# A change to a kernel

A Trainium2 kernel in raw Bass. Each change is traced through the code before it is run; then its result is given, and at the end why.

## The inputs

From the reference program:

~~~python
kernel_name = 'mk_adaln_d1_jaxref_r8_92bda3'
~~~

The reference program's inputs, by name, type and shape:

~~~text
L0_attn_x: float32 [4, 1024, 128]
L0_attn_Wq: float32 [128, 128]
L0_attn_Wk: float32 [128, 128]
L0_attn_Wv: float32 [128, 128]
L0_attn_Wo: float32 [128, 128]
L0_ffn_rw1: float32 [128, 128]
L0_ffn_rb1: float32 [128]
L0_ffn_rw2: float32 [128, 8]
L0_ffn_rb2: float32 [8]
L0_ffn_we1: float32 [8, 128, 512]
L0_ffn_be1: float32 [8, 512]
L0_ffn_we2: float32 [8, 512, 128]
L0_ffn_be2: float32 [8, 128]
L0_c: float32 [4, 128]
L0_wmod: float32 [128, 768]
~~~

## The kernel

This version passes the check below. Parts that the changes do not touch are left out, as marked.

~~~python
from contextlib import ExitStack
import concourse.bass as bass
import concourse.mybir as mybir
import numpy as np
F32 = mybir.dt.float32
BF16 = mybir.dt.bfloat16
I32 = mybir.dt.int32
ALU = mybir.AluOpType
ACT = mybir.ActivationFunctionType
AX = mybir.AxisListType
P = 128
B, S, D = 4, 1024, 128
HEADS, HD = 16, 8
NE, HID = 8, 512
NT = S // P
GH = 4
GROUPS = HEADS // GH
NG = B * GROUPS
GF = GH * HD
EPS = 1e-5
BANK = 512
TERMS = ((0, 0), (0, 1), (1, 0), (1, 1), (0, 2), (2, 0))
TERM_ROWS = len(TERMS) * HD
SCORE_ROWS = TERM_ROWS + 3
ROW_TILE = P // 2
# ... lines 26 to 33 left out
SETS = 3
ROUTE_BANKS = 2
HC = HID // P
EARLY = B - 1
ROOM = (EARLY * S // P, S // P)
TILES = (EARLY * 2 * S // P + NE - 1, 2 * S // P + NE - 1)
FIRST_ROOM = (0, NE * ROOM[0] + 1)
SLOT_TILES = FIRST_ROOM[1] + NE * ROOM[1] + 1
ALL_TILES = sum(TILES)
SLOT_W = D + 1
WRING = 4
# ... lines 45 to 50 left out
PAD = 4
ROUTE = ("ctx0", "ctx1", "proj0", "proj1", "turn0", "turn1", "router0", "router1", "logits0", "logits1", "counts")
class Count:
    def __init__(self):
        self.seen = 0
    def at(self, n):
        self.seen = max(self.seen, n)
        return n
    def more(self, n=1):
        return self.at(self.seen + n)
    def back(self, n=None):
        n = self.seen if n is None else n
        self.seen -= n
        return -n
def build(nc, t):
    with ExitStack() as ctx:
        def sb(name, shape, dt=F32):
            return ctx.enter_context(nc.sbuf_tensor(name, shape, dt))
        def scratch(name, shape, dt):
            return nc.dram_tensor(name, shape, dt, kind="Internal").ap()
        k = {
            "q_terms": scratch("q_terms", [len(TERMS), NG, 2, HD, 2, S], BF16),
            "k_terms": scratch("k_terms", [len(TERMS), NG, 2, HD, 2, S], BF16),
            "slots": scratch("slots", [SLOT_TILES * P, SLOT_W], F32),
            "y_rows": scratch("y_rows", [YRING + 2 * B * S, D], F32),
            "x": sb("x_sb", [P, B, NT, D]),
            "mod": sb("mod", [P, B, 6, D]),
            "ident": sb("ident", [P, P]),
            "ident16": sb("ident16", [P, P], BF16),
            "rsqrt_exp": sb("rsqrt_exp", [P, NT]),
            "wo": sb("wo", [P, D]), "rw1": sb("rw1", [P, D]), "rw2": sb("rw2", [P, NE]),
            "rb1": sb("rb1", [P, 1]), "rb2": sb("rb2", [P, NE]),
            "before": sb("before", [P, P]),
            "v": sb("v", [P, NG, NT, GF]),
            "ctx": sb("ctx", [P, 2, NT, D]),
            "w_all": sb("w_all", [P, NE, W_END]),
            "w_down": sb("w_down", [P, NE, HC, D]),
            "weights_in": ctx.enter_context(nc.semaphore("weights_in")),
        }
        k["routing"] = routing(nc, ctx, k)
        with ExitStack() as operands:
            for name in ("q_set", "k_set"):
                k[name] = [operands.enter_context(nc.sbuf_tensor(f"{name}{i}", [P, 2, S], BF16)) for i in range(SETS)]
            k["v_grp"] = [operands.enter_context(nc.sbuf_tensor(f"v_grp{i}", [P, NT, GH, 32], F32))
                          for i in range(2)]
            k["set_in"] = [operands.enter_context(nc.semaphore(f"set_in{i}")) for i in range(SETS)]
            k["zero_rows"] = operands.enter_context(nc.sbuf_tensor("zero_rows", [P, CLEAR * SLOT_W], F32))
            k["slots_cleared"] = operands.enter_context(nc.semaphore("slots_cleared"))
            k["parts"] = [operands.enter_context(nc.sbuf_tensor(f"parts{i}", [P, 3, S], BF16)) for i in range(2)]
            for name in ("parts_ready", "parts_stored"):
                k[name] = operands.enter_context(nc.semaphore(name))
            prepare(nc, t, k)
# ... lines 103 to 108 stand in the diff
        for r in range(2):
            row = ROW_TILE * r
            sp.dma_start(dst[row:row + TERM_ROWS, :, :],
                         src[:, group, r].rearrange("t f u n -> t f (u n)")).then_inc(k["set_in"][i], 16)
# ... lines 113 to 122 stand in the diff
            return ctx.enter_context(nc.sbuf_tensor(name, shape, dt))
# ... lines 124 to 140 stand in the diff
        h_t = sb("h_t1", [P, S])
        rot = [sb(f"rot{i}", [P, S]) for i in range(2)]
        rest = [sb(f"rest{i}", [P, S]) for i in range(2)]
# ... lines 144 to 375 stand in the diff
def turned_in(s):
    return s // NT - 1 if s % NT == 0 and s else None
ROUTE_AT = dict(zip(ROUTE, (0, 2, 5, 8, 24, 26, 29, 31, 34, 36, 45)))
def route_time(s):
    b, n = divmod(s - 4, GROUPS * STEPS)
    return b - 1, n
def beside(s):
    found = []
    if (g := negated_in(s)) is not None:
        found.append(("negated", g))
    if (chunk := turned_in(s)) is not None:
        found.append(("turned", chunk))
    b, n = route_time(s)
    if 0 <= b < EARLY:
        found += [(what, b) for what in ROUTE if ROUTE_AT[what] == n]
    return found
def score_slots():
    order = [("negated", 0)] + [(0, place) for place in range(GH)] + [(1, 0)]
# ... lines 394 to 400 left out
    return {what: n for n, what in enumerate(order)}
# ... lines 402 to 405 left out
def split_in(s):
    last = units(s)[1]
    return last // UNITS if last is not None and last % UNITS == UNITS - 1 else None
def attend(nc, t, k):
    with ExitStack() as ctx:
        def sb(name, shape, dt=F32):
            return ctx.enter_context(nc.sbuf_tensor(name, shape, dt))
        def psum(name, shape, dt=F32):
            return ctx.enter_context(nc.psum_tensor(name, shape, dt))
        def sem(name):
            return ctx.enter_context(nc.semaphore(name))
        q_set, k_set, set_in, v_grp = (k[name] for name in ("q_set", "k_set", "set_in", "v_grp"))
        probs = sb("probs", [P, RING, GH, BANK])
# ... lines 419 to 423 left out
        ctx_t = [sb(f"ctx_t{i}", [P, BANK]) for i in range(2)]
        turned = [sb(f"turned{i}", [P, BANK]) for i in range(2)]
        inv_sum = [sb(f"inv_sum{i}", [P, 4 * GH]) for i in range(2)]
        ps_max = [psum(f"ps_max{i}", [P, 2 * BANK]) for i in range(2)]
        ps_scores = [psum(f"ps_scores{i}", [P, BANK]) for i in range(BANKS_S)]
        ps_ctx = psum("ps_ctx", [P, BANK])
        rows_in = [sem(f"rows_in{i}") for i in range(SETS)]
# ... lines 431 to 436 left out
        max_step, max_steps = sem("max_step"), Count()
# ... lines 438 to 443 left out
        spare = [part[:].rearrange("p a s -> p (a s)").bitcast(F32)[:, 0:S] for part in k["parts"]]
# ... lines 445 to 447 left out
        def _(sp):
            def negated_rows(g):
                sp.wait_ge(slot_taken, SLOT["negated", g] + 1)
                for head in range(GH):
                    row = ROW_TILE * (head % 2) + TERM_ROWS
                    sp.dma_start(q_set[g % SETS][row:row + 3, head // 2, :],
                                 max_rows[g % 2][head * 3 * NT:(head + 1) * 3 * NT, :]
                                 ).then_inc(rows_in[g % SETS], 16)
            clear = k["slots"].rearrange("(n p r) w -> n p (r w)", p=P, r=CLEAR)
            def clear_slots(first, n):
                for i in range(first, min(first + n, CLEARS)):
                    sp.dma_start(clear[i], k["zero_rows"][:]).then_inc(k["slots_cleared"], 16)
            def load_weights():
                w_all, w_down = k["w_all"], k["w_down"]
                sp.dma_start(w_all[:, :, W_UP:W_B1], t["we1"].rearrange("e d h -> d e h")).then_inc(k["weights_in"], 16)
                sp.dma_start(w_all[:, :, W_B1:W_B2], t["be1"]).then_inc(k["weights_in"], 16)
                for e in range(NE):
                    sp.dma_start(w_all[:, e, W_B2:W_END],
                                 t["be2"][e:e + 1, :].to_broadcast([P, D])).then_inc(k["weights_in"], 16)
                    sp.dma_start(w_down[:, e],
                                 t["we2"][e].rearrange("(c p) d -> p c d", p=P)).then_inc(k["weights_in"], 16)
            for g in range(1, SETS):
# ... lines 470 to 476 stand in the diff
                if g == 8:
                    load_weights()
                negated_rows(g)
                if g + SETS - 1 < NG:
                    sp.wait_ge(set_used, g)
                    load_set(sp, k, g + SETS - 1)
        @block.gpsimd
        def _(pool):
            def fill(g):
                if g >= 2:
                    pool.wait_ge(v_used, g - 1)
                pool.tensor_copy(v_grp[g % 2][:, :, :, 0:HD].rearrange("p t h f -> p (t h) f"),
                                 k["v"][:, g].rearrange("p t (h f) -> p (t h) f", h=GH)).then_inc(v_ready, 1)
            def norm_ctx(chunk):
                b, g, c = chunk // 2 // GROUPS, chunk // 2 % GROUPS, chunk % 2
                pool.wait_ge(sums_inverted, chunk + 1)
                view = turned[chunk % 2][:].rearrange("p (t h c) -> p t h c", h=GH, c=32)
                out = k["ctx"][:, b % 2, 4 * c:4 * c + 4, GF * g:GF * (g + 1)].rearrange("p t (h f) -> p t h f", h=GH)
                pool.tensor_tensor(out, view[:, :, :, 0:HD],
                                   inv_sum[chunk % 2][:].rearrange("p (t h) -> p t h", h=GH).unsqueeze(3)
                                   .to_broadcast([P, 4, GH, HD]), ALU.mult).then_inc(r.ctx_ready, 1)
            def split_max(g):
# ... lines 499 to 501 left out
                pool.wait_ge(max_step, max_steps.more())
                pool.tensor_tensor(max_rest[:], top[:], out[:, :, 0, :], ALU.subtract).then_inc(max_step, 1)
                pool.wait_ge(max_step, max_steps.more())
                pool.tensor_copy(out[:, :, 1, :], max_rest[:]).then_inc(max_step, 1)
                pool.wait_ge(max_step, max_steps.more())
                pool.tensor_tensor(out[:, :, 2, :], max_rest[:], out[:, :, 1, :],
                                   ALU.subtract).then_inc(max_parts_ready, 1)
            def step(s):
# ... lines 510 to 512 left out
                if (done := split_in(s)) is not None:
                    split_max(done)
                if (chunk := turned_in(s)) is not None:
                    norm_ctx(chunk)
                b, n = route_time(s)
                if 0 <= b < EARLY:
                    if n == 10:
                        pool.wait_ge(slot_taken, SLOT["proj1", b] + 1)
                        rows.gate(b)
                        rows.residual(b)
                    if n == 17:
                        route.scale(b)
                        rows.norm(b, 0)
                        rows.norm(b, 1)
                    if n == 20:
                        rows.modulate(b)
                        rows.shift(b)
# ... lines 530 to 558 left out
        def _(pe):
            def max_scores(n):
                g, u, tile, c = n // UNITS, n // 2 % 2, n % UNITS // 4, n % 2
                if n % UNITS == 0:
                    pe.wait_ge(set_in[g % SETS], 16 * LOADS * (g // SETS + 1))
                if n >= 2:
                    pe.wait_ge(max_taken, n - 1)
                for r in range(2):
                    rows = slice(ROW_TILE * r, ROW_TILE * r + TERM_ROWS)
                    ins = pe.matmul(ps_max[n % 2][:, r * BANK:(r + 1) * BANK],
                                    q_set[g % SETS][rows, u, tile * P:(tile + 1) * P],
                                    k_set[g % SETS][rows, u, c * BANK:(c + 1) * BANK],
                                    start=True, stop=True)
                ins.then_inc(max_scores_ready, 1)
# ... lines 573 to 577 left out
            def scores(s, place):
                head, g, c, tile = place, s // STEPS, s // NT % 2, s % NT
                if s % STEPS == 0 and place == 0:
                    pe.wait_ge(rows_in[g % SETS], 16 * GH * (g // SETS + 1))
# ... lines 582 to 587 left out
            def add_ctx(s):
# ... lines 589 to 594 left out
                for head in range(GH):
                    ins = pe.matmul(ps_ctx[32 * head:32 * head + 32, :], v_grp[g % 2][:, tile, head, :],
                                    probs[:, s % RING, head, :], start=tile == 0, stop=tile == NT - 1)
                    if head == 0 and s % STEPS == STEPS - 1:
                        ins.then_inc(set_used, 1)
                    if head == 0 and s % STEPS == 0 and s:
                        ins.then_inc(v_used, 1)
                ins.then_inc(ctx_added, 1)
            def turn_negated(g):
                bank = bank_of(("negated", g))
                pe.wait_ge(max_parts_ready, g + 1)
                pe.transpose(bank[:].bitcast(BF16)[0:GH * 3 * NT, 0:P],
                             max_parts[g % 2][:].rearrange("p h c t -> p (h c t)"),
                             k["ident16"][:]).then_inc(slot_ready, 1)
            def turn_ctx(chunk):
                bank = bank_of(("turned", chunk))
                pe.wait_ge(ctx_t_ready, chunk + 1)
                for i in range(4):
                    ins = pe.transpose(bank[:, i * P:(i + 1) * P], ctx_t[chunk % 2][:, i * P:(i + 1) * P],
                                       k["ident"][:])
                ins.then_inc(slot_ready, 1)
# ... lines 616 to 636 left out
            def route_slot(what, b):
                if what == "ctx0":
                    pe.wait_ge(r.ctx_ready, CHUNKS // B * (b + 1))
                if what in ("turn0", "turn1"):
                    pe.wait_ge(r.h_ready, b + 1)
# ... lines 642 to 660 left out
        def _(act):
            def exp(s, place):
# ... lines 663 to 666 left out
                act.activation(probs[:, s % RING, place, :], ps_scores[n % BANKS_S][:], ACT.Exp,
                               scale=float(HD) ** -0.5).then_inc(slot_taken, 1)
            def copy_ctx(chunk):
                act.wait_ge(ctx_added, NT * (chunk + 1))
                act.copy(ctx_t[chunk % 2][:], ps_ctx[:]).then_inc(ctx_t_ready, 1)
            def copy_turned(chunk):
# ... lines 673 to 676 left out
                act.copy(turned[chunk % 2][:], ps_scores[n % BANKS_S][:]).then_inc(slot_taken, 1)
# ... lines 678 to 721 left out
        def _(dve):
# ... lines 723 to 733 left out
            def invert_sums(chunk):
                dve.wait_ge(slot_taken, SLOT["turned", chunk] + 1)
                view = turned[chunk % 2][:].rearrange("p (t c) -> p t c", c=32)
                dve.reciprocal(inv_sum[chunk % 2][:], view[:, :, HD]).then_inc(sums_inverted, 1)
# ... lines 738 to 746 left out
            def route_piece(s, place):
# ... lines 748 to 750 left out
                at = 2 * n + place
# ... lines 752 to 778 left out
def routing(nc, ctx, k):
    def sb(name, shape, dt=F32):
        return ctx.enter_context(nc.sbuf_tensor(name, shape, dt))
    def sem(name):
        return ctx.enter_context(nc.semaphore(name))
    r = Routing()
    r.wo, r.rw1, r.rw2, r.rb1, r.rb2, r.before = (k[name] for name in ("wo", "rw1", "rw2", "rb1", "rb2", "before"))
    r.h = sb("h2", [P, NT, SLOT_W])
    r.stats, r.mean_var = sb("stats2", [P, NT, 6]), sb("mean_var2", [P, NT, 2])
    r.var_eps, r.scale = sb("var_eps2", [P, NT]), sb("scale2", [P, NT])
# ... lines 789 to 823 left out
    r.var_ready = sem("var2_ready")
    r.scale_ready = sem("scale2_ready")
    r.h_ready = sem("h2_ready")
# ... lines 827 to 833 left out
    r.pool_step, r.pool_steps = sem("route_pool_step"), Count()
    r.dve_step, r.dve_steps = sem("route_dve_step"), Count()
# ... lines 836 to 838 left out
def route_buffers(r, sb, suffix, ctx_t=None, attn=None):
# ... lines 840 to 842 left out
    r.xn = sb(f"route_xn{suffix}", [P, NT, D])
    r.h_t, r.router_act = sb(f"route_h_t{suffix}", [P, S]), sb(f"router_act{suffix}", [P, S])
# ... lines 845 to 848 left out
def route_rows(eng, k, r, step, steps, parts):
    def mod(b, i, at):
        return k["mod"][:, b, i, :].unsqueeze(1).to_broadcast([P, at.stop - at.start, D])
    def by_parts(op):
        n = NT // parts
        for i in range(parts):
            op(slice(n * i, n * (i + 1))).then_inc(step, 1)
        eng.wait_ge(step, steps.more(parts))
    def gate(b):
        by_parts(lambda at: eng.tensor_tensor(r.gated[:, at], r.attn[:, at], mod(b, 2, at), ALU.mult))
    def residual(b):
        by_parts(lambda at: eng.tensor_tensor(k["x"][:, b, at], k["x"][:, b, at], r.gated[:, at], ALU.add))
        eng.sem_inc(r.x1_ready, 1)
    def norm(b, half):
        if half == 0:
            eng.wait_ge(r.scale_ready, b + 1)
        for i in range(half * NT // 2, (half + 1) * NT // 2):
            eng.tensor_scalar(r.xn[:, i, :], k["x"][:, b, i, :], r.mean_var[:, i, 0:1], r.scale[:, i:i + 1],
                              ALU.subtract, ALU.mult).then_inc(step, 1)
        eng.wait_ge(step, steps.more(NT // 2))
    def modulate(b):
        by_parts(lambda at: eng.tensor_tensor(r.xn[:, at], r.xn[:, at], mod(b, 4, at), ALU.mult))
    def shift(b):
# ... lines 872 to 874 left out
        eng.sem_inc(r.h_ready, 1)
    def update(b):
        by_parts(lambda at: eng.tensor_tensor(r.gated[:, at], r.h[:, at, 0:D], mod(b, 5, at), ALU.mult))
        by_parts(lambda at: eng.tensor_tensor(k["x"][:, b, at], k["x"][:, b, at], r.gated[:, at], ALU.add))
        eng.sem_inc(r.x2_ready, 1)
    rows = Steps()
    rows.gate = gate
    rows.residual = residual
    rows.norm = norm
    rows.modulate = modulate
    rows.shift = shift
    rows.update = update
    return rows
def route_on_pool(pool, k, r):
    def tables():
# ... lines 890 to 898 left out
        pool.tensor_scalar(r.rb1_half[:], r.rb1[:], 0.5, None, ALU.mult).then_inc(r.tables_ready, 1)
        pool.wait_ge(r.tables_ready, 10)
        for e in range(NE):
            pool.memset(r.order[:, e:e + 1], float(NE - e)).then_inc(r.tables_ready, 1)
            pool.memset(r.lower[:, e, 0:max(e, 1)], float(e > 0)).then_inc(r.tables_ready, 1)
            for stage in range(2):
                for slot in (r.first_slot, r.next_slot):
                    pool.memset(slot[stage][:, e:e + 1],
                                float(P * (FIRST_ROOM[stage] + ROOM[stage] * e))).then_inc(r.tables_ready, 1)
        for n in range(max(TILES)):
            pool.memset(r.tile_no[:, n, :], float(n)).then_inc(r.tables_ready, 1)
        pool.wait_ge(r.tables_ready, r.TABLES)
    def scale(b):
        pool.wait_ge(r.var_ready, b + 1)
        pool.tensor_tensor(r.scale[:], r.var_eps[:], k["rsqrt_exp"][:], ALU.pow).then_inc(r.scale_ready, 1)
# ... lines 914 to 924 left out
    def silu(half):
        for i in range(2):
            at = slice(half * BANK + i * BANK // 2, half * BANK + (i + 1) * BANK // 2)
# ... lines 928 to 930 left out
        for i in range(2):
            at = slice(half * BANK + i * BANK // 2, half * BANK + (i + 1) * BANK // 2)
# ... lines 933 to 937 left out
    steps.scale = scale
# ... lines 939 to 941 left out
def route_on_act(act, k, r, own_silu):
    to = {"ctx": r.ctx_t, "turn": r.h_t}
    def take(what, bank):
        if what == "counts":
            return act.copy(r.counted[:].rearrange("p k t e -> p (k t e)"), bank[:, 0:2 * (PAD + NT) * NE])
        half = int(what[-1])
        columns = slice(half * BANK, (half + 1) * BANK)
        tiles = slice(half * NT // 2, (half + 1) * NT // 2)
# ... lines 950 to 967 left out
def route_places(eng, k, r, step, steps):
    wide = [P, NT, NE]
    def link(ins):
        ins.then_inc(step, 1)
        eng.wait_ge(step, steps.more())
# ... lines 973 to 976 left out
    def slots(b, stage):
        room = r.next_slot[stage]
        before, of, back = r.counted[:, 0, PAD:], r.counted[:, 1], 1
        for run in r.run:
            link(eng.tensor_tensor(run[:, PAD:], of[:, PAD:], of[:, PAD - back:PAD + NT - back], ALU.add))
            of, back = run[:], 2 * back
# ... lines 983 to 1000 left out
def route_on_dve(dve, k, r):
    step, steps = r.dve_step, r.dve_steps
    def link(ins):
        ins.then_inc(step, 1)
        dve.wait_ge(step, steps.more())
    def stats(b, tile):
# ... lines 1007 to 1048 left out
    def tiles(stage):
        n, at = TILES[stage], sum(TILES[:stage])
# ... lines 1051 to 1076 left out
    made.stats = stats
    made.variance = variance
    made.tiles = tiles
    return made
def route_on_pe(pe, k, r):
# ... lines 1082 to 1085 left out
    def run(what, b, bank):
# ... lines 1087 to 1091 left out
        half = int(what[-1])
        if what[:-1] == "logits":
            for i in range(NT // 2):
                tile = half * NT // 2 + i
                ins = pe.matmul(bank[:, i * NE:(i + 1) * NE], r.router_act[:, tile * P:(tile + 1) * P], r.rw2[:],
# ... lines 1097 to 1100 left out
        for i in range(NT // 2):
            tile = half * NT // 2 + i
            out = bank[:, i * P:(i + 1) * P]
            if what[:-1] == "ctx":
                ins = pe.transpose(out, k["ctx"][:, b % 2, tile, :], k["ident"][:])
            elif what[:-1] == "turn":
                ins = pe.transpose(out, r.h[:, tile, 0:D], k["ident"][:])
            else:
                ins = pe.matmul(out, r.ctx_t[:, tile * P:(tile + 1) * P], r.wo[:], start=True, stop=True)
# ... lines 1110 to 1117 left out
def mix(nc, t, k):
    with ExitStack() as ctx:
        def sb(name, shape, dt=F32):
            return ctx.enter_context(nc.sbuf_tensor(name, shape, dt))
        def psum(name, shape, dt=F32):
            return ctx.enter_context(nc.psum_tensor(name, shape, dt))
        def sem(name):
            return ctx.enter_context(nc.semaphore(name))
# ... lines 1126 to 1133 left out
        ps_t = [psum(f"ps_slots_t{i}", [P, BANK]) for i in range(2)]
# ... lines 1135 to 1164 left out
        def _(sp):
            tiles = k["slots"].rearrange("(n p) w -> n p w", p=P)
            y_rows = k["y_rows"][YRING:, :].rearrange("(n b t p) d -> n b p t d", n=2, b=B, p=P)
            out = t["out"].rearrange("b (t p) d -> b p t d", p=P)
            def load(n):
# ... lines 1170 to 1172 left out
                at = sp.value_load(r.tile_at[0:1, n:n + 1], min_val=0, max_val=SLOT_TILES - 1)
# ... lines 1174 to 1239 left out
        def _(act):
# ... lines 1241 to 1244 left out
            def hidden(n):
                act.wait_ge(up_ready, n + 1)
                for c in range(HC):
                    ins = act.activation(hid[n % 2][:, c, :], ps_up[n % 2][:, c * P:(c + 1) * P], ACT.Silu,
                                         bias=w_tile[n % WRING][:, W_B1 + c:W_B1 + c + 1])
# ... lines 1250 to 1264 left out
        def _(dve):
# ... lines 1266 to 1280 left out
            def link(ins):
                ins.then_inc(combine_step, 1)
                dve.wait_ge(combine_step, combine_steps.more())
            def weigh(b, n, part):
# ... lines 1285 to 1287 left out
                tiles = rows[b % EARLY][n][:, part]
# ... lines 1289 to 1293 left out
            def gate_sum(b, part):
                tiles = rows[b % EARLY][0][:, part]
                gate = k["mod"][:, b, 5, :].unsqueeze(1).to_broadcast([P, part.stop - part.start, D])
# ... lines 1297 to 1305 left out
                dve.tensor_tensor(gated_weight[n][:], k["mod"][:, LATE, 5, :].unsqueeze(1).to_broadcast([P, NT, D]),
                                  r.weight[:, LATE, n].unsqueeze(2).to_broadcast([P, NT, D]),
                                  ALU.mult).then_inc(gated_ready, 1)
# ... lines 1309 to 1386 left out
        def _(pe):
# ... lines 1388 to 1391 left out
            def up(n):
                pe.wait_ge(w_ready, n + 1)
                pe.wait_ge(slots_t_ready, n + 1)
                for c in range(HC):
                    ins = pe.matmul(ps_up[n % 2][:, c * P:(c + 1) * P], w_tile[n % WRING][:, c * P:(c + 1) * P],
                                    slots_t[n % 2][:], start=True, stop=True)
                ins.then_inc(up_ready, 1)
            def down(n):
# ... lines 1400 to 1403 left out
                for c in range(HC):
                    ins = pe.matmul(ps_down[n % 2][:, 0:D], hid[n % 2][:, c, :], w_down[:, e, c, :],
# ... lines 1406 to 1467 left out
~~~

## The check

Each version is built for the chip and then run in the instruction-level simulator with its race detector on. The run must end, and the outputs must be finite and agree with the reference within bounds. A version can fail by a data race, a semaphore race, a deadlock, NaN or inf, wrong values, a read of memory that it has not written, or a refusal by the build. The simulator fills memory that was never written with NaN and refuses most reads of bytes that still belong to an earlier tile. The race detector takes semaphore waits and drains, with what follows from them, as order. Queue order serves between TensorE's matmuls and transposes, except in the row-tile case below; on another engine it does not order a compute instruction's write after an earlier compute instruction's read, whatever the distance. It also counts as data races, when nothing orders them, two engines on one PSUM bank and 32-partition quadrant, reads included; two matmuls from different row tiles of one tiling mode into one bank and quadrant; and two Pool instructions in which different Q7 cores both read or both write the same 16 partitions, the cores being counted from each operand's start partition. A wait on an engine's compute instruction covers its earlier compute instructions. Most reads of SBUF or PSUM bytes last written under another tensor's name are refused, padding included.

## Change 1, to the kernel above

~~~diff
--- before.py
+++ after.py
@@ -103,6 +103,7 @@
             attend(nc, t, k)
         mix(nc, t, k)
 LOADS = 4
+MINUS_ONES = float(np.array([0xBF80BF80], np.uint32).view(np.float32)[0])
 def load_set(sp, k, group):
     i = group % SETS
     for dst, src in ((k["q_set"][i], k["q_terms"]), (k["k_set"][i], k["k_terms"])):
@@ -113,10 +114,9 @@
 def store_parts(sp, k, b):
     for qk, name in enumerate(("q_terms", "k_terms")):
         terms = k[name].rearrange("t (b g) r f u n -> t b (g r f u) n", b=B)
-        sp.wait_ge(k["parts_ready"], qk + 1)
+        sp.wait_ge(k["parts_ready"], 2 * b + qk + 1)
         for n, term in enumerate(TERMS):
             sp.dma_start(terms[n, b], k["parts"][qk][:, term[qk], :]).then_inc(k["parts_stored"], 16)
-    sp.sem_inc(k["parts_ready"], -2)
 def prepare(nc, t, k):
     with ExitStack() as ctx:
         def sb(name, shape, dt=F32):
@@ -124,17 +124,17 @@
         def sem(name):
             return ctx.enter_context(nc.semaphore(name))
         c_t = sb("c_t", [P, B])
-        silu_c = sb("silu_c", [P, B])
         silu_cb = sb("silu_cb", [P, B, P])
         wmod = sb("wmod", [P, 6 * D])
         wq, wk, wv = sb("wq", [P, D]), sb("wk", [P, D]), sb("wv", [P, D])
         rope = sb("rope", [P, S])
         g_sign = sb("g_sign", [P, B * 2, D])
         g_size = sb("g_size", [P, B * 2, D])
-        stats = sb("stats", [P, NT, 6])
-        mean_var = sb("mean_var", [P, NT, 2])
-        var_eps = sb("var_eps", [P, NT])
-        scale = sb("scale", [P, NT])
+        stats = sb("stats", [P, B, NT, 6])
+        mean_var = sb("mean_var", [P, B, NT, 2])
+        var_eps = sb("var_eps", [P, B, NT])
+        scale = sb("scale", [P, B, NT])
+        shift = sb("shift", [P, B, NT])
         xn = sb("xn", [P, NT, D])
         xm = sb("xm", [P, NT, D])
         h = sb("h", [P, NT, D])
@@ -144,232 +144,227 @@
         parts, parts_stored = k["parts"], k["parts_stored"]
         ps = [ctx.enter_context(nc.psum_tensor(f"prep{i}", [P, 2 * BANK], F32)) for i in range(4)]
         ps_t, ps_q, ps_k, ps_v = ps
-        consts_in = sem("consts_in")
-        x_in = sem("x_in")
-        ident_ready = sem("ident_ready")
-        silu_c_ready = sem("silu_c_ready")
+        c_in, wmod_in, weights_in, rope_in = sem("c_in"), sem("wmod_in"), sem("qkv_weights_in"), sem("rope_in")
+        first_x_in = [sem(f"first_x_in{half}") for half in range(2)]
+        x_in = [sem(f"x_in{b}") for b in range(1, B)]
         later_consts_in = sem("later_consts_in")
+        ident_zeroed, ident_ready = sem("ident_zeroed"), sem("ident_ready")
         zeros_ready = sem("zeros_ready")
+        constants_ready = sem("constants_ready")
         silu_cb_ready = sem("silu_cb_ready")
         mod_ps_ready = sem("mod_ps_ready")
+        mod_copied = sem("mod_copied")
         mod_ready = sem("mod_ready")
         dve_done = sem("prep_dve_done")
-        pool_done = sem("prep_pool_done")
-        var_ready = sem("var_ready")
-        scale_ready = sem("scale_ready")
+        var_ready, scale_ready, shift_ready = sem("var_ready"), sem("scale_ready"), sem("shift_ready")
         xn_ready = sem("xn_ready")
-        xn_used = sem("xn_used")
+        xm_ready = sem("xm_ready")
         h_ready = sem("h_ready")
-        h_used = sem("h_used")
-        h_t_ps_ready = sem("h_t_ps_ready")
-        h_t_ready = sem("h_t_ready")
-        qk_ps_ready = sem("qk_ps_ready")
-        v_ps_ready = sem("v_ps_ready")
-        rot_ready = sem("rot_ready")
-        part0_ready = sem("part0_ready")
-        rest_ready = sem("rest_ready")
-        part1_ready = sem("part1_ready")
+        h_t_ps_ready, h_t_ready = sem("h_t_ps_ready"), sem("h_t_ready")
+        qk_ps_ready, v_ps_ready, v_taken = sem("qk_ps_ready"), sem("v_ps_ready"), sem("v_taken")
+        rot_ready, part0_ready = sem("rot_ready"), sem("part0_ready")
+        rest_ready, part1_ready = sem("rest_ready"), sem("part1_ready")
         parts_ready = k["parts_ready"]
         block = ctx.enter_context(nc.Block())
-        loads = [(c_t, t["c_t"]), (wmod, t["wmod"]), (wq, t["wq_t"]), (wk, t["wk_t"]), (wv, t["wv_t"]),
-                 (rope, t["rope"])]
+        HALF = [slice(0, NT // 2), slice(NT // 2, NT)]
+        x_rows = t["x"].rearrange("b (t p) d -> p b t d", p=P)
         later_loads = [(k["wo"], t["wo_t"]), (k["rw1"], t["rw1"]), (k["rw2"], t["rw2"]), (k["rb1"], t["rb1"]),
                        (k["rb2"], t["rb2"].to_broadcast([P, NE])), (k["before"], t["before"])]
         @block.sync
         def _(sp):
-            for dst, src in loads:
-                sp.dma_start(dst[:], src).then_inc(consts_in, 16)
-            sp.dma_start(k["x"][:], t["x"].rearrange("b (t p) d -> p b t d", p=P)).then_inc(x_in, 16)
+            for n, half in enumerate(HALF):
+                sp.dma_start(k["x"][:, 0, half], x_rows[:, 0, half]).then_inc(first_x_in[n], 16)
+            for dst, src in ((wq, t["wq_t"]), (wk, t["wk_t"]), (wv, t["wv_t"])):
+                sp.dma_start(dst[:], src).then_inc(weights_in, 16)
+            sp.dma_start(k["x"][:, 1], x_rows[:, 1]).then_inc(x_in[0], 16)
+            sp.dma_start(rope[:], t["rope"]).then_inc(rope_in, 16)
+            for b in range(2, B):
+                sp.dma_start(k["x"][:, b], x_rows[:, b]).then_inc(x_in[b - 1], 16)
             for dst, src in later_loads:
                 sp.dma_start(dst[:], src).then_inc(later_consts_in, 16)
-            with sp.Fori(0, 2) as b:
+            for b in range(2):
                 store_parts(sp, k, b)
             load_set(sp, k, 0)
-            with sp.Fori(2, B - 1) as b:
-                store_parts(sp, k, b)
+            store_parts(sp, k, 2)
             sp.wait_ge(later_consts_in, 16 * len(later_loads))
         @block.gpsimd
         def _(pool):
-            own = Count()
-            pool.memset(k["rsqrt_exp"][:], -0.5).then_inc(pool_done, 1)
-            pool.memset(k["ident"][:], 0.0).then_inc(pool_done, 1)
-            pool.memset(k["ident16"][:], 0.0).then_inc(pool_done, 1)
-            pool.wait_ge(pool_done, own.more(3))
+            pool.memset(k["rsqrt_exp"][:], -0.5).then_inc(ident_zeroed, 1)
+            pool.memset(k["ident"][:], 0.0).then_inc(ident_zeroed, 1)
+            pool.memset(k["ident16"][:], 0.0).then_inc(ident_zeroed, 1)
+            pool.wait_ge(ident_zeroed, 3)
             for m in ("ident", "ident16"):
                 pool.affine_select(out=k[m][:], in_=k[m][:], compare_op=ALU.not_equal, fill=1.0, base=0,
                                    pattern=[[-1, P]], channel_multiplier=1).then_inc(ident_ready, 1)
-            pool.sem_inc(pool_done, own.back())
-            var, normed = Count(), Count()
-            def norm_scale():
-                pool.wait_ge(var_ready, var.more())
-                pool.tensor_tensor(scale[:], var_eps[:], k["rsqrt_exp"][:], ALU.pow).then_inc(scale_ready, 1)
-                pool.sem_inc(var_ready, var.back())
-            pool.sem_inc(h_used, 1)
+            def norm_scale(b):
+                pool.wait_ge(var_ready, b + 1)
+                pool.tensor_tensor(scale[:, b], var_eps[:, b], k["rsqrt_exp"][:], ALU.pow).then_inc(scale_ready, 1)
             def modulate(b):
                 shape = [P, NT // 2, D]
-                for half in range(2):
-                    tiles = slice(half * NT // 2, (half + 1) * NT // 2)
-                    pool.wait_ge(xn_ready, normed.more())
-                    pool.tensor_tensor(xm[:, tiles], xn[:, tiles], k["mod"][:, b, 1, :].unsqueeze(1).to_broadcast(shape),
-                                       ALU.mult).then_inc(pool_done, 1)
-                    pool.wait_ge(pool_done, own.more())
-                    if half == 0:
-                        pool.wait_ge(h_used, 1)
-                        pool.sem_inc(h_used, -1)
-                    else:
-                        pool.sem_inc(xn_used, 1)
-                    pool.tensor_tensor(h[:, tiles], xm[:, tiles], k["mod"][:, b, 0, :].unsqueeze(1).to_broadcast(shape),
+                pool.wait_ge(mod_ready, b + 1)
+                for n, half in enumerate(HALF):
+                    pool.wait_ge(xn_ready, 2 * b + n + 1)
+                    pool.tensor_tensor(xm[:, half], xn[:, half], k["mod"][:, b, 1, :].unsqueeze(1).to_broadcast(shape),
+                                       ALU.mult).then_inc(xm_ready, 1)
+                    pool.wait_ge(xm_ready, 2 * b + n + 1)
+                    if b:
+                        pool.wait_ge(h_t_ps_ready, 2 * b - 1 + n)
+                    pool.tensor_tensor(h[:, half], xm[:, half], k["mod"][:, b, 0, :].unsqueeze(1).to_broadcast(shape),
                                        ALU.add).then_inc(h_ready, 1)
-                pool.sem_inc(xn_ready, normed.back(2))
-                pool.sem_inc(pool_done, own.back(2))
-            for i in range(2):
-                pool.memset(k["v_grp"][i][:], 0.0).then_inc(zeros_ready, 1)
-                if i == 0:
-                    norm_scale()
+            pool.memset(k["v_grp"][0][:], 0.0).then_inc(zeros_ready, 1)
+            pool.memset(k["v_grp"][1][:], 0.0).then_inc(zeros_ready, 1)
+            norm_scale(0)
+            norm_scale(1)
+            modulate(0)
+            modulate(1)
+            for b in range(2, B):
+                norm_scale(b)
+                modulate(b)
             pool.memset(k["zero_rows"][:], 0.0)
-            pool.wait_ge(mod_ready, 1)
-            with pool.Fori(0, B - 1) as b:
-                modulate(b)
-                norm_scale()
-            modulate(B - 1)
         @block.scalar
         def _(act):
-            act.wait_ge(consts_in, 16 * len(loads))
-            act.activation(silu_c[:], c_t[:], ACT.Silu).then_inc(silu_c_ready, 1)
-            h_t_ps, v_ps = Count(), Count()
-            rotated, rests, stored = Count(), Count(), Count()
-            act.sem_inc(parts_stored, 16 * 2 * len(TERMS))
-            with act.Fori(0, B) as b:
+            act.dma_start(c_t[:], t["c_t"]).then_inc(c_in, 16)
+            act.dma_start(wmod[:], t["wmod"]).then_inc(wmod_in, 16)
+            act.wait_ge(c_in, 16)
+            act.activation(silu_cb[:], c_t[:].unsqueeze(2).to_broadcast([P, B, P]), ACT.Silu).then_inc(silu_cb_ready, 1)
+            mod = k["mod"][:].rearrange("p b s d -> p (b s d)")
+            def copy_mod(b):
+                act.wait_ge(mod_ps_ready, b + 1)
+                for half in range(2):
+                    at = (2 * b + half) * 3 * D
+                    act.copy(mod[:, at:at + 3 * D], ps[b][:, half * BANK:half * BANK + 3 * D]).then_inc(mod_copied, 1)
+            def norm_rows(b):
+                act.wait_ge(shift_ready, b + 1)
+                for n in range(2):
+                    if b:
+                        act.wait_ge(xm_ready, 2 * (b - 1) + n + 1)
+                    for i in range(n * NT // 2, (n + 1) * NT // 2):
+                        ins = act.activation(xn[:, i, :], k["x"][:, b, i, :], ACT.Identity,
+                                             bias=shift[:, b, i:i + 1], scale=scale[:, b, i:i + 1])
+                    ins.then_inc(xn_ready, 1)
+            copy_mod(0)
+            norm_rows(0)
+            for b in range(1, B):
+                copy_mod(b)
+            v_of = k["v"].rearrange("p (b g) t f -> p b g t f", b=B)
+            for b in range(B):
+                if b:
+                    act.wait_ge(v_ps_ready, b)
                 for c in range(2):
-                    act.wait_ge(h_t_ps_ready, h_t_ps.more())
+                    act.wait_ge(h_t_ps_ready, 2 * b + c + 1)
                     act.copy(h_t[:, c * BANK:(c + 1) * BANK],
                              ps_t[:, c * BANK:(c + 1) * BANK]).then_inc(h_t_ready, 1)
-                act.wait_ge(parts_stored, stored.more(16 * 2 * len(TERMS)))
+                if b + 1 < B:
+                    norm_rows(b + 1)
+                if b:
+                    act.wait_ge(parts_stored, 16 * 2 * len(TERMS) * b)
                 for qk in range(2):
-                    act.wait_ge(rot_ready, rotated.more())
+                    act.wait_ge(rot_ready, 2 * b + qk + 1)
                     act.copy(parts[qk][:, 0, :], rot[qk][:]).then_inc(part0_ready, 1)
                 for qk in range(2):
-                    act.wait_ge(rest_ready, rests.more())
+                    act.wait_ge(rest_ready, 2 * b + qk + 1)
                     act.copy(parts[qk][:, 1, :], rest[qk][:]).then_inc(part1_ready, 1)
-                act.wait_ge(v_ps_ready, v_ps.more())
-                v_of = k["v"].rearrange("p (b g) t f -> p b g t f", b=B)
-                act.copy(v_of[:, b], ps_v[:].rearrange("p (t g f) -> p g t f", t=NT, g=GROUPS))
-                act.sem_inc(h_t_ps_ready, h_t_ps.back(2))
-                act.sem_inc(parts_stored, stored.back(16 * 2 * len(TERMS)))
-                act.sem_inc(rot_ready, rotated.back(2))
-                act.sem_inc(rest_ready, rests.back(2))
-                act.sem_inc(v_ps_ready, v_ps.back(1))
+                act.wait_ge(v_ps_ready, b + 1)
+                act.copy(v_of[:, b], ps_v[:].rearrange("p (t g f) -> p g t f", t=NT, g=GROUPS)).then_inc(v_taken, 1)
         @block.vector
         def _(dve):
-            own, scaled = Count(), Count()
+            own = Count()
             def link(ins):
                 ins.then_inc(dve_done, 1)
                 dve.wait_ge(dve_done, own.more())
             def norm_variance(b):
-                for i in range(NT):
-                    dve.bn_stats(stats[:, i, :], k["x"][:, b, i, :]).then_inc(dve_done, 1)
+                for half in range(2):
+                    if b == 0:
+                        dve.wait_ge(first_x_in[half], 16)
+                    elif half == 0:
+                        dve.wait_ge(x_in[b - 1], 16)
+                    for i in range(half * NT // 2, (half + 1) * NT // 2):
+                        dve.bn_stats(stats[:, b, i, :], k["x"][:, b, i, :]).then_inc(dve_done, 1)
                 dve.wait_ge(dve_done, own.more(NT))
                 for i in range(NT):
-                    dve.bn_aggr(mean_var[:, i, :], stats[:, i, :]).then_inc(dve_done, 1)
+                    dve.bn_aggr(mean_var[:, b, i, :], stats[:, b, i, :]).then_inc(dve_done, 1)
                 dve.wait_ge(dve_done, own.more(NT))
-                dve.tensor_scalar(var_eps[:], mean_var[:, :, 1], EPS, None, ALU.add).then_inc(var_ready, 1)
-            def norm_rows(b):
-                dve.wait_ge(scale_ready, scaled.more())
-                dve.wait_ge(xn_used, 1)
-                dve.sem_inc(xn_used, -1)
-                for i in range(NT):
-                    ins = dve.tensor_scalar(xn[:, i, :], k["x"][:, b, i, :], mean_var[:, i, 0:1],
-                                            scale[:, i:i + 1], ALU.subtract, ALU.mult)
-                    if i % 4 == 3:
-                        ins.then_inc(xn_ready, 1)
-                dve.sem_inc(dve_done, own.back())
-                dve.sem_inc(scale_ready, scaled.back())
-            dve.sem_inc(xn_used, 1)
-            dve.wait_ge(x_in, 16)
+                dve.tensor_scalar(var_eps[:, b], mean_var[:, b, :, 1], EPS, None, ALU.add).then_inc(var_ready, 1)
+            def norm_shift(b):
+                dve.wait_ge(scale_ready, b + 1)
+                dve.scalar_tensor_tensor(out=shift[:, b], in0=mean_var[:, b, :, 0], scalar=-1.0, in1=scale[:, b],
+                                         op0=ALU.mult, op1=ALU.mult).then_inc(shift_ready, 1)
             norm_variance(0)
-            dve.wait_ge(silu_c_ready, 1)
-            dve.tensor_copy(silu_cb[:], silu_c[:].unsqueeze(2).to_broadcast([P, B, P])).then_inc(silu_cb_ready, 1)
-            norm_rows(0)
-            mod = k["mod"][:].rearrange("p b s d -> p (b s d)")
-            for b in range(B):
-                dve.wait_ge(mod_ps_ready, b + 1)
-                for half in range(2):
-                    at = (2 * b + half) * 3 * D
-                    dve.tensor_copy(mod[:, at:at + 3 * D],
-                                    ps[b][:, half * BANK:half * BANK + 3 * D]).then_inc(dve_done, 1)
-            dve.wait_ge(dve_done, own.more(2 * B))
-            trio = k["mod"][:].rearrange("p b (u s) d -> p (b u) s d", u=2)
-            gate, one_c = trio[:, :, 2, :], trio[:, :, 1, :]
-            link(dve.tensor_scalar(g_sign[:], gate, 0.0, 2.0, ALU.is_ge, ALU.mult))
-            link(dve.scalar_tensor_tensor(out=g_size[:], in0=gate, scalar=-1.0, in1=gate, op0=ALU.mult, op1=ALU.max))
-            link(dve.tensor_scalar(g_size[:], g_size[:], 0.25, None, ALU.max))
-            link(dve.tensor_scalar(one_c, one_c, 1.0, None, ALU.add))
-            dve.scalar_tensor_tensor(out=gate, in0=g_sign[:], scalar=-1.0, in1=g_size[:], op0=ALU.add,
-                                     op1=ALU.mult).then_inc(mod_ready, 1)
-            dve.sem_inc(dve_done, own.back())
-            dve.wait_ge(consts_in, 16 * len(loads))
-            qk_ps = Count()
-            part0, part1 = Count(), Count()
-            def split(b, norm_next):
-                if norm_next:
-                    norm_variance(b + 1)
-                    norm_rows(b + 1)
-                for qk in range(2):
-                    dve.wait_ge(qk_ps_ready, qk_ps.more())
-                    dve.tensor_tensor(rot[qk][:], ps[1 + qk][:], rope[:], ALU.mult).then_inc(rot_ready, 1)
-                for qk in range(2):
-                    dve.wait_ge(part0_ready, part0.more())
-                    dve.tensor_tensor(rest[qk][:], rot[qk][:], parts[qk][:, 0, :],
-                                      ALU.subtract).then_inc(rest_ready, 1)
-                for qk in range(2):
-                    dve.wait_ge(part1_ready, part1.more())
-                    dve.tensor_tensor(parts[qk][:, 2, :], rest[qk][:], parts[qk][:, 1, :],
-                                      ALU.subtract).then_inc(parts_ready, 1)
-                dve.sem_inc(qk_ps_ready, qk_ps.back())
-                dve.sem_inc(part0_ready, part0.back())
-                dve.sem_inc(part1_ready, part1.back())
+            for i in range(2):
+                for r in range(2):
+                    dve.memset(k["k_set"][i][ROW_TILE * r + 32:ROW_TILE * (r + 1), :, :].bitcast(F32), MINUS_ONES)
+            norm_shift(0)
+            for r in range(2):
+                dve.memset(k["k_set"][2][ROW_TILE * r + 32:ROW_TILE * (r + 1), :, :].bitcast(F32), MINUS_ONES)
             dve.wait_ge(zeros_ready, 2)
             for i in range(2):
                 dve.memset(k["v_grp"][i][:, :, :, HD:HD + 1], 1.0)
-            for i in range(SETS):
-                for r in range(2):
-                    dve.memset(k["k_set"][i][ROW_TILE * r + 32:ROW_TILE * (r + 1), :, :], -1.0)
-            with dve.Fori(0, B - 1) as b:
-                split(b, True)
-            split(B - 1, False)
+            trio = k["mod"][:].rearrange("p b (u s) d -> p b u s d", u=2)
+            dve.wait_ge(mod_copied, 2)
+            dve.tensor_scalar(trio[:, 0, :, 1, :], trio[:, 0, :, 1, :], 1.0, None, ALU.add).then_inc(mod_ready, 1)
+            norm_variance(1)
+            dve.wait_ge(mod_copied, 2 * B)
+            dve.tensor_scalar(trio[:, 1:, 0, 1, :], trio[:, 1:, 0, 1, :], 1.0, None, ALU.add).then_inc(dve_done, 1)
+            dve.tensor_scalar(trio[:, 1:, 1, 1, :], trio[:, 1:, 1, 1, :], 1.0, None, ALU.add).then_inc(dve_done, 1)
+            norm_shift(1)
+            gate = k["mod"][:].rearrange("p b (u s) d -> p (b u) s d", u=2)[:, :, 2, :]
+            dve.tensor_scalar(g_sign[:], gate, 0.0, 2.0, ALU.is_ge, ALU.mult).then_inc(dve_done, 1)
+            dve.wait_ge(dve_done, own.more(3))
+            dve.sem_inc(mod_ready, B - 1)
+            link(dve.scalar_tensor_tensor(out=g_size[:], in0=gate, scalar=-1.0, in1=gate, op0=ALU.mult, op1=ALU.max))
+            link(dve.tensor_scalar(g_size[:], g_size[:], 0.25, None, ALU.max))
+            dve.scalar_tensor_tensor(out=gate, in0=g_sign[:], scalar=-1.0, in1=g_size[:], op0=ALU.add, op1=ALU.mult)
+            dve.wait_ge(rope_in, 16)
+            for b in range(B):
+                for qk in range(2):
+                    dve.wait_ge(qk_ps_ready, 2 * b + qk + 1)
+                    dve.tensor_tensor(rot[qk][:], ps[1 + qk][:], rope[:], ALU.mult).then_inc(rot_ready, 1)
+                for qk in range(2):
+                    dve.wait_ge(part0_ready, 2 * b + qk + 1)
+                    dve.tensor_tensor(rest[qk][:], rot[qk][:], parts[qk][:, 0, :],
+                                      ALU.subtract).then_inc(rest_ready, 1)
+                if b + 2 < B:
+                    norm_variance(b + 2)
+                for qk in range(2):
+                    dve.wait_ge(part1_ready, 2 * b + qk + 1)
+                    dve.tensor_tensor(parts[qk][:, 2, :], rest[qk][:], parts[qk][:, 1, :],
+                                      ALU.subtract).then_inc(parts_ready, 1)
+                if b + 2 < B:
+                    norm_shift(b + 2)
         @block.tensor
         def _(pe):
             pe.wait_ge(silu_cb_ready, 1)
-            pe.wait_ge(consts_in, 16 * len(loads))
+            pe.wait_ge(wmod_in, 16)
             for b in range(B):
                 for half in range(2):
                     ins = pe.matmul(ps[b][:, half * BANK:half * BANK + 3 * D], silu_cb[:, b, :],
                                     wmod[:, half * 3 * D:(half + 1) * 3 * D], start=True, stop=True)
                 ins.then_inc(mod_ps_ready, 1)
             pe.wait_ge(ident_ready, 2)
-            pe.wait_ge(mod_ready, 1)
-            h_in, h_t_in = Count(), Count()
-            with pe.Fori(0, B):
-                for i in range(NT):
-                    if i % 4 == 0:
-                        pe.wait_ge(h_ready, h_in.more())
-                    ins = pe.transpose(ps_t[:, i * P:(i + 1) * P], h[:, i, :], k["ident"][:])
-                    if i % 4 == 3:
-                        ins.then_inc(h_t_ps_ready, 1)
-                pe.wait_ge(h_t_ready, h_t_in.more(2))
-                for w, out in ((wq, ps_q), (wk, ps_k)):
+            pe.wait_ge(weights_in, 16 * 3)
+            pe.wait_ge(mod_copied, 2 * B)
+            for b in range(B):
+                for n in range(2):
+                    pe.wait_ge(h_ready, 2 * b + n + 1)
+                    if b:
+                        pe.wait_ge(h_t_ready, 2 * (b - 1) + n + 1)
+                    for i in range(n * NT // 2, (n + 1) * NT // 2):
+                        ins = pe.transpose(ps_t[:, i * P:(i + 1) * P], h[:, i, :], k["ident"][:])
+                    ins.then_inc(h_t_ps_ready, 1)
+                for qk, w in enumerate((wq, wk)):
+                    if b:
+                        pe.wait_ge(rot_ready, 2 * (b - 1) + qk + 1)
                     for c in range(2):
-                        ins = pe.matmul(out[:, c * BANK:(c + 1) * BANK], w[:], h_t[:, c * BANK:(c + 1) * BANK],
+                        pe.wait_ge(h_t_ready, 2 * b + c + 1)
+                        ins = pe.matmul(ps[1 + qk][:, c * BANK:(c + 1) * BANK], w[:], h_t[:, c * BANK:(c + 1) * BANK],
                                         start=True, stop=True)
-                        if w is wq and c == 0:
-                            ins.then_inc(h_used, 1)
                     ins.then_inc(qk_ps_ready, 1)
+                if b:
+                    pe.wait_ge(v_taken, b)
                 for i in range(NT):
                     ins = pe.matmul(ps_v[:, i * P:(i + 1) * P], h_t[:, i * P:(i + 1) * P], wv[:],
                                     start=True, stop=True)
                 ins.then_inc(v_ps_ready, 1)
-                pe.sem_inc(h_ready, h_in.back(2))
-                pe.sem_inc(h_t_ready, h_t_in.back(2))
 def negated_in(s):
     g = (s + 5) // STEPS
     return g if (s + 5) % STEPS == 0 and 0 < g < NG else None
@@ -470,7 +465,7 @@
                 load_set(sp, k, g)
             store_parts(sp, k, B - 1)
             negated_rows(0)
-            sp.wait_ge(k["parts_stored"], 16 * 2 * len(TERMS))
+            sp.wait_ge(k["parts_stored"], 16 * 2 * len(TERMS) * B)
             per_group = 9
             for g in range(1, NG):
                 clear_slots((g - 1) * per_group, per_group)
~~~

### Trace

1. Hunks in order.
- `MINUS_ONES`: one fp32 word made of two bf16 -1.0 halves.
- `store_parts`: waits on `2 * b + qk + 1`, and the -2 is gone.
- Buffers: `silu_c` removed; `stats`, `mean_var`, `var_eps` and `scale` gain a B axis; `shift` added.
- Semaphores: separate input semaphores, plus `ident_zeroed`, `mod_copied`, `shift_ready`, `xm_ready`, `v_taken`.
- SP: x loads split, batches unrolled.
- Pool: unrolled, `zero_rows` memset moved last.
- ACT: takes the c_t/wmod loads, the mod copies and the `norm_rows` work.
- DVE: variance and shift, fp32 memsets of `k_set`, +1 on mod in three pieces.
- PE: waits per half.
- attend: `parts_stored` is awaited at `* B`.

2. Space and operands. `stats` adds 576 bytes per partition, `mean_var` 192, `var_eps` and `scale` 96 each, `shift` 128, and `silu_c` frees 16. That is about 1 KiB. 0xBF80 is bf16 -1.0, so the word 0xBF80BF80 is finite and exact in fp32. The memsets cover partitions 32-63 and 96-127, 1024 words each, the same bytes as before. ACT Silu with a step-0 input and ACT Identity with [P,1] scale and bias are legal. The two SBUF inputs of `norm_shift` both start at partition 0.

3. Loads. x batch 0 has one semaphore per half, and DVE waits on each. Batches 1 to 3 use `x_in[0..2]`, and `norm_variance(b)` waits on `x_in[b - 1]`. The q/k/v weights share one semaphore awaited at its full 48. rope, c_t and wmod each have their own. ACT reads x after `shift_ready`, which DVE raises after its x wait, so ACT inherits that order.

4. mod. PE fills `ps[0..3]`, two banks each. `copy_mod(b)` waits on `mod_ps_ready` b+1 and gives 2 increments, 8 in all. PE reuses the banks only after `mod_copied` 8. The +1 for batch 0 covers slots 1 and 4 after `mod_copied` 2. For batches 1-3, `trio[:, 1:, 0, 1, :]` and `trio[:, 1:, 1, 1, :]` cover the same slots after 8. No slot gets the +1 twice and none is missed.

5. Could `sem_inc(mod_ready, B - 1)` come too early? `dve_done` is 16 after variance 0 and 32 after variance 1; two +1 pieces and `g_sign` make 35. `own.more(3)` gives 35, so both pieces are complete, as is the earlier instruction that raised `mod_ready` to 1. The value then goes to 4, ordered. The links are 36 and 37. The last gate write touches slots 2 and 5, while Pool reads slots 0 and 1. Its earlier readers are covered by 35 and 36.

6. Variance and scale. Each batch has its own slice, so nothing is overwritten. `bn_aggr` follows a wait for all 8 `bn_stats`; `var_eps` follows a wait for all 8 `bn_aggr`. `norm_shift` waits on `scale_ready` b+1 and computes -mean*scale. ACT's x*scale+shift then equals (x-mean)*scale up to rounding.

7. xn and xm. ACT overwrites xn half n of batch 1 after `xm_ready` n+1, the multiply that read it. Pool overwrites its own xm: is the earlier read by the h add ordered? Queue order alone would not do. Before multiply (1,0), Pool has waited on `xm_ready` 2, from multiply (0,1), which stands behind add (0,0). Before multiply (1,1) it waits on 3, which stands behind add (0,1). Batches 2 and 3 repeat this with 4 to 7. The reads are covered.

8. h. For b=1, Pool waits on `h_t_ps_ready` 1 and 2, exactly the batch 0 transposes of those halves; for b=3 it waits on 5 and 6. PE waits on `h_ready` 2b+n+1.

9. PSUM. A transpose into `ps_t` half n at b=1 waits on `h_t_ready` n+1, ACT's copy out of that bank. The q/k matmuls wait on `rot_ready` 2(b-1)+qk+1, DVE's read. `ps_v` waits on `v_taken` b. `h_t` is overwritten by ACT after `v_ps_ready` b, raised by the last V matmul, behind every q/k matmul. No two engines share a bank unordered.

10. rot, rest, parts on DVE. Rewriting rot at b=1 needs DVE's own subtract of b=0 finished. DVE waited on `part1_ready` 1 and 2, and ACT raised those after `rest_ready` 1 and 2. Rewriting rest needs the last subtract of b=0 finished. DVE waits on `part0_ready` 3, which ACT raises after `parts_stored` 192, and SP stored after `parts_ready` 1 and 2. The same chain protects all three parts from the DMA reads.

11. `parts_stored`. Batch b's 12 DMAs add 192. Could batch 1 stores help meet 192? They need `parts_ready` 3, which depends on ACT having passed 192. No mixing for 384 or 576 either. attend's `store_parts(B - 1)` waits on 7 and 8, and DVE reaches 8. The total is 768 = 192*4, as awaited. Group 0 is loaded after SP saw `parts_ready` 4, hence after batch 0's stores landed and after the `k_set` memsets. Groups 3 and up follow the 768 wait. Other uses of these two semaphores in attend, if any, lie in left-out lines; so do the users of `spare`.

12. Deadlock. Pool's `norm_scale(1)` precedes `modulate(0)`. DVE's variance 1 needs only `mod_copied` 2, `zeros_ready` and x, none of which waits on `modulate(0)`. `mod_copied` 8 needs ACT past `norm_rows(0)`, which needs `shift_ready` 1. `norm_rows(1)` follows the `h_t` copies of batch 0 and needs `shift_ready` 2, raised before DVE's batch loop. `norm_shift(2)` needs Pool past `modulate(1)`, fed by `norm_rows(1)`, which ACT has already done. ACT's `norm_rows(2)` at b=1 needs shift 3, from the end of DVE b=0. For batch 3, variance 3 comes in DVE b=1, Pool's scale 3 after `modulate(2)`, ACT's `norm_rows(3)` at b=2. No cycle.

13. Removed or trailing increments. `zero_rows`, the final gate write and the K ones are read in attend, after the prepare block ends. The old code's last V copy, also without an increment, rested on that block end. `v_grp` ones follow `zeros_ready` 2.

14. Weighing. No printed line shows a race, a cycle or a miscount. The riskiest new access is DVE's rewrite of rest and parts without the old resets, closed by `act.wait_ge(parts_stored, 16 * 2 * len(TERMS) * b)`. What remains is an unseen wait on an old semaphore value, or the slightly different rounding of the norm near a routing tie. The forecast is a pass.

Verdict before the run: it passes the check (chance of passing: 85 in 100).

### Result

The version passed the check. It also gave the right result on a Trainium2 chip.

## Why change 1 passed

A near version failed with a semaphore race:

~~~text
SemaphoreRace: DVE (I-304) waits for semaphore $128 x_in0 >= 16, which can be met by SP (I-52) (incremented it to 16) and also by SP (I-53) (incremented it to 32): on hardware the wait may pass after either.
~~~

From that version to this one:

~~~diff
--- before.py
+++ after.py
@@ -146,5 +146,6 @@
         ps_t, ps_q, ps_k, ps_v = ps
         c_in, wmod_in, weights_in, rope_in = sem("c_in"), sem("wmod_in"), sem("qkv_weights_in"), sem("rope_in")
-        x_in = [sem(f"x_in{b}") for b in range(B)]
+        first_x_in = [sem(f"first_x_in{half}") for half in range(2)]
+        x_in = [sem(f"x_in{b}") for b in range(1, B)]
         later_consts_in = sem("later_consts_in")
         ident_zeroed, ident_ready = sem("ident_zeroed"), sem("ident_ready")
@@ -172,12 +173,12 @@
         @block.sync
         def _(sp):
-            for half in HALF:
-                sp.dma_start(k["x"][:, 0, half], x_rows[:, 0, half]).then_inc(x_in[0], 16)
+            for n, half in enumerate(HALF):
+                sp.dma_start(k["x"][:, 0, half], x_rows[:, 0, half]).then_inc(first_x_in[n], 16)
             for dst, src in ((wq, t["wq_t"]), (wk, t["wk_t"]), (wv, t["wv_t"])):
                 sp.dma_start(dst[:], src).then_inc(weights_in, 16)
-            sp.dma_start(k["x"][:, 1], x_rows[:, 1]).then_inc(x_in[1], 16)
+            sp.dma_start(k["x"][:, 1], x_rows[:, 1]).then_inc(x_in[0], 16)
             sp.dma_start(rope[:], t["rope"]).then_inc(rope_in, 16)
             for b in range(2, B):
-                sp.dma_start(k["x"][:, b], x_rows[:, b]).then_inc(x_in[b], 16)
+                sp.dma_start(k["x"][:, b], x_rows[:, b]).then_inc(x_in[b - 1], 16)
             for dst, src in later_loads:
                 sp.dma_start(dst[:], src).then_inc(later_consts_in, 16)
@@ -274,6 +275,8 @@
             def norm_variance(b):
                 for half in range(2):
-                    if b == 0 or half == 0:
-                        dve.wait_ge(x_in[b], 16 * (half + 1) if b == 0 else 16)
+                    if b == 0:
+                        dve.wait_ge(first_x_in[half], 16)
+                    elif half == 0:
+                        dve.wait_ge(x_in[b - 1], 16)
                     for i in range(half * NT // 2, (half + 1) * NT // 2):
                         dve.bn_stats(stats[:, b, i, :], k["x"][:, b, i, :]).then_inc(dve_done, 1)
~~~

The place most likely to break is the first read of `x`, now that batch 0 arrives as two DMAs. `bn_stats` on half 0 may start only when that half has landed. The line that keeps this right is `first_x_in = [sem(f"first_x_in{half}") for half in range(2)]`, with `dve.wait_ge(first_x_in[half], 16)`. Each semaphore has one DMA of 16, so 16 means that half and nothing else.

The near version sent both halves to `x_in[0]` and waited for `16 * (half + 1)`. Its message names DVE's wait `x_in0 >= 16`, which SP's I-52 or I-53 can meet. These are the two half loads.

The deciding rule, from the message, is that a wait must not be satisfiable by an increment that is ordered neither after the wait nor after the increments that the wait counts. The Trainium skill's page on DMA gives the mechanism: a DMA's 16 is made of separate engine completions, so with two in flight on one semaphore the later one's early completions can fill the count. Stale `x` in the near version on a chip is therefore possible, but that was not run.

`weights_in` is also shared, by three loads, but PE waits only for the full `16 * 3`. The `parts_stored` total of 192 cannot be mixed, because batch 1's stores need `parts_ready` 3, which lies behind ACT's 192 wait.

The trace in hindsight. The forecast was right. Step 3 decided the risk that the near run exposes: one semaphore per half of batch 0, and one per later batch. Step 11 closed the same kind of risk for `parts_stored`: 12 DMAs of 16 give 192 a batch, 768 in all.

Step 12 is false in "needs only `mod_copied` 2, `zeros_ready` and x". `norm_shift(0)` stands earlier on DVE, so `scale_ready` 1 is needed too. `norm_scale(0)` supplies it ahead of `norm_scale(1)`, so no cycle arises.

Step 14's riskiest access, `rest` and `parts`, is properly closed but is not what the near run broke. The pass settles the doubts left open on left-out lines in steps 11 and 14: old semaphore values, `spare`, and rounding near a routing tie.

To carry over. When one load is split into pieces so that a consumer can start early, check that each piece waited on separately has its own semaphore, or that a later piece is issued only after the wait for the earlier one or after the earlier one has landed. Where neither holds, several DMAs in flight may share one only if the wait is for their full total.
